# A change to a kernel

A Trainium2 kernel in raw Bass. Each change is traced through the code before it is run; then its result is given, and at the end why.

## The inputs

The reference program's inputs, by name, type and shape:

~~~text
x: float32 [32, 256, 256]
ctx_1024: float32 [32, 256, 256]
L0_attn_norm_w: float32 [256]
L0_attn_norm_b: float32 [256]
L0_attn_qkv_w: float32 [768, 256]
L0_attn_qkv_b: float32 [768]
L0_attn_proj_w: float32 [256, 256]
L0_attn_proj_b: float32 [256]
L0_xattn_ifgate_w: float32 [16, 768]
L0_xattn_ifgate_b: float32 [16]
L0_xattn_outnorm_w: float32 [256]
L0_ffn_router_w: float32 [8, 256]
L0_ffn_w1: float32 [8, 512, 256]
L0_ffn_b1: float32 [8, 512]
L0_ffn_w2: float32 [8, 256, 512]
L0_ffn_b2: float32 [8, 256]
L1_attn_time_mix_k: float32 [1, 1, 256]
L1_attn_time_mix_v: float32 [1, 1, 256]
L1_attn_time_mix_r: float32 [1, 1, 256]
L1_attn_time_decay: float32 [256]
L1_attn_time_first: float32 [256]
L1_attn_Wk: float32 [256, 256]
L1_attn_Wv: float32 [256, 256]
L1_attn_Wr: float32 [256, 256]
L1_attn_Wo: float32 [256, 256]
L1_xattn_Wq: float32 [256, 256]
L1_xattn_bq: float32 [256]
L1_xattn_Wk: float32 [256, 256]
L1_xattn_bk: float32 [256]
L1_xattn_Wv: float32 [256, 256]
L1_xattn_bv: float32 [256]
L1_xattn_Wo: float32 [256, 256]
L1_xattn_bo: float32 [256]
L1_ffn_W_in: float32 [256, 1024]
L1_ffn_b_in: float32 [1024]
L1_ffn_W_out: float32 [1024, 256]
L1_ffn_b_out: float32 [256]
~~~

## The kernel

This version passes the check below. Parts that the changes do not touch are left out, as marked.

~~~python
import concourse.bass as bass
from concourse import mybir
from contextlib import ExitStack
FP = mybir.dt.float32
BF = mybir.dt.bfloat16
ALU = mybir.AluOpType
ACT = mybir.ActivationFunctionType
AX = mybir.AxisListType
B, S, D = 32, 256, 256
P = 128
NT = B * S // P
TB = S // P
DC = D // P
PAIR = 2
TRIPS = B // PAIR
# ... lines 16 to 301 left out
LANES4 = 4
GROUPS = B // LANES4
HEADS = 8
HD = D // HEADS
CAP = 15.0
QUAD = 4
QUADS = B * HEADS // QUAD
COLS = 3 * P
PARTS = 3
def layer0_mlstm(nc, t, d, bank):
    ctx = ExitStack()
    with ctx:
        sb = lambda n, shape, dt=FP: ctx.enter_context(nc.sbuf_tensor("b_" + n, shape, dt))
        s = {"pre": sb("pre", [P, 2, GROUPS, S]), "queries": nc.dram_tensor("queries", (B, P, DC, S), FP).ap(), "part": sb("part", [P, PARTS]), "minus": sb("minus", [P, LANES4, HEADS, P], BF),
# ... lines 316 to 318 left out
def mlstm_gates(nc, t, d, bank, s):
    ctx = ExitStack()
    with ctx:
# ... lines 322 to 338 left out
        def _(sp):
# ... lines 340 to 352 left out
            for g in range(GROUPS):
# ... lines 354 to 356 left out
                if g + 2 < GROUPS:
                    load(g + 2)
            for k in range(2):
                for j in LANES:
                    sp.wait_ge(stored[k][j], 16 * GROUPS // 2)
# ... lines 362 to 373 left out
        def _(dve):
# ... lines 375 to 392 left out
            for g in range(GROUPS):
# ... lines 394 to 403 left out
        def _(pe):
# ... lines 405 to 429 left out
            for g in range(GROUPS):
                if g + 1 < GROUPS:
# ... lines 432 to 434 left out
        def _(act):
# ... lines 436 to 449 left out
            for g in range(GROUPS):
                if g + 1 < GROUPS:
                    turned(g + 1)
                squash(g)
def mlstm_heads(nc, t, d, bank, s):
    ctx = ExitStack()
    with ctx:
        sem = signals(nc, ctx, "b_")
        sb = lambda n, shape, dt=FP: ctx.enter_context(nc.sbuf_tensor("b_" + n, shape, dt))
        R4 = range(QUAD)
# ... lines 460 to 475 left out
                 "sq", "small", "q_in", "rms_ln", "rms", "scale", "y", "yg", "x_done", "took_wait")
        (soft0, soft_ready, chain, top3_ready, gT_raw, gT_ready, mT_raw, em0, em_ready, c_free, dd_raw, decay_ready, sc_raw, sm_ready, pv_raw, oT_ready,
         bt_raw, o_ready, sq_ready, small, q_in, rms_ln, rms_ready, scale_ready, y_ready, yg_ready, x_done, took_wait) = (sem(n) for n in names)
        c_in = [sem(f"c_in{k}") for k in range(2)]
        SC, DD, O, DEN = bank[0:4], bank[4:6], bank[6], bank[7]
        LOADS, PREP, NORM = 48, 10, 7
        late = slice(S, COLS)
        by_lane = lambda a: a.rearrange("p (n j r) -> p n j r", n=TB, j=LANES4)[:, :, :, 0:HEADS]
        wide = lambda a: a[:, 0:COLS].rearrange("p (x y) -> p x y", x=3)[:, 0:3:2, :]
        heads_of = lambda a: a.rearrange("p n (h e) -> p n h e", h=HEADS)
        dens_of = lambda a: a[:, :, D:COLS].rearrange("p n (r x) -> p n x r", r=QUAD)[:, :, 0:2, :]
        by_c = lambda a: a.rearrange("p n (c r) -> p n c r", c=2)
        block = ctx.enter_context(nc.Block())
        @block.sync
        def _(sp):
            for b in range(B):
                if b > 1:
                    sp.wait_ge(pv_raw, 2 * (b - 1))
                for dst, src in ((qT, s["queries"]), (cT, d["ctxT"]), (cn, d["ctx"])):
                    sp.dma_start(dst[b % 2][:], src[b]).then_inc(c_in[b % 2], 16)
        @block.gpsimd
        def _(pool):
            for b in range(B):
                values = o[b % 2][:, :, 0:D]
                x = t["X"][:, b * TB:(b + 1) * TB, :]
                pool.wait_ge(o_ready, 2 * (b + 1))
                nc.gpsimd.tensor_tensor(sq[:], values, values, ALU.mult).then_inc(sq_ready, 1)
                pool.wait_ge(scale_ready, b + 1)
                nc.gpsimd.tensor_tensor(heads_of(y[:]), heads_of(values), scale[:, :, :, None].to_broadcast([P, TB, HEADS, HD]), ALU.mult).then_inc(y_ready, 1)
                pool.wait_ge(y_ready, b + 1)
                nc.gpsimd.tensor_tensor(yg[:], y[:], gain[:, None, :].to_broadcast([P, TB, D]), ALU.mult).then_inc(yg_ready, 1)
                pool.wait_ge(yg_ready, b + 1)
                nc.gpsimd.tensor_tensor(x, yg[:], x, ALU.add).then_inc(x_done, 1)
        @block.scalar
        def _(act):
            act.preload_act_table_set("natural_log_exp_and_others")
            def softplus(g):
                if g:
                    act.wait_ge(chain, PREP * g)
                nc.scalar.activation(soft[:], s["pre"][:, 1, g, :], ACT.Exp, scale=-CAP).then_inc(soft0, 1)
                act.wait_ge(soft0, g + 1)
                nc.scalar.activation(soft[:], soft[:], ACT.Ln, bias=1.0).then_inc(soft_ready, 1)
            def exp(q, r):
                act.wait_ge(dd_raw, q * QUAD + r + 1)
                if q:
                    act.wait_ge(sm_ready, (q - 1) * QUAD + r + 1)
                g, j, h = q // 8, q // 2 % LANES4, QUAD * (q % 2) + r
                if q % 8 == 0 and r == 0:
                    act.wait_ge(gT_ready, g + 1)
                own = lambda n: gT[g % 2][:, n, j, h:h + 1]
                nc.scalar.activation(decay[r][:, 0:S], DD[r % 2][:, 0:S], ACT.Exp, bias=own(0))
                nc.scalar.activation(decay[r][:, late], DD[r % 2][:, late], ACT.Exp, bias=own(1)).then_inc(decay_ready, 1)
            def gathered(b):
                act.wait_ge(pv_raw, 2 * (b + 1))
                if b:
                    act.wait_ge(bt_raw, 2 * b)
                turned = b % LANES4 == 2 and b // LANES4 + 1 < GROUPS
                if b % LANES4 == 0:
                    act.wait_ge(mT_raw, b // LANES4 + 1)
                if turned:
                    act.wait_ge(gT_raw, b // LANES4 + 2)
                nc.scalar.activation(oT[:, 0:2, :], O[:].rearrange("p (c s) -> p c s", c=2), ACT.Copy).then_inc(oT_ready, 1)
                nc.scalar.activation(oT[:, 2, :], DEN[:, 0:S], ACT.Copy).then_inc(oT_ready, 1)
                if b % LANES4 == 0:
                    if b > LANES4:
                        act.wait_ge(q_in, b - LANES4)
                    nc.scalar.activation(em[b // LANES4 % 2][:], by_lane(DEN[:, S:2 * S]), ACT.Exp, scale=-1.0).then_inc(em0, 1)
                if turned:
                    nc.scalar.activation(gT[(b // LANES4 + 1) % 2][:], by_lane(DEN[:, S:2 * S]), ACT.Copy).then_inc(gT_ready, 1)
            def back(b):
                if b > 1:
                    act.wait_ge(y_ready, b - 1)
                for n in range(TB):
                    act.wait_ge(bt_raw, 2 * b + n + 1)
                    nc.scalar.activation(o[b % 2][:, n, :], DD[n][:, 0:COLS], ACT.Copy).then_inc(o_ready, 1)
            def root(b):
                act.wait_ge(q_in, b + 1)
                nc.scalar.activation(rms[:], rms[:], ACT.Ln, scale=1.0 / HD, bias=tiny[:]).then_inc(rms_ln, 1)
                act.wait_ge(rms_ln, b + 1)
                nc.scalar.activation(rms[:], rms[:], ACT.Exp, scale=-0.5).then_inc(rms_ready, 1)
# ... lines 556 to 571 stand in the diff
        @block.tensor
        def _(pe):
            def distances(q, r):
                b, c = q // 2, q % 2
                j, h, out = b % LANES4, QUAD * c + r, DD[r % 2]
# ... lines 577 to 584 stand in the diff
                nc.tensor.matmul(out[:, 0:COLS], minus[:, j, h, :], top3[b // LANES4 % 2][:], start=True, stop=False)
                nc.tensor.matmul(wide(out), t["identb"][:], t["maskneg"][:].rearrange("p (x y) -> p x y", x=2), start=False, stop=True).then_inc(dd_raw, 1)
            def scores(q):
                b, c = q // 2, q % 2
                if c == 0:
                    pe.wait_ge(c_in[b % 2], (b // 2 + 1) * LOADS)
                if q:
                    pe.wait_ge(sm_ready, q * QUAD)
                key, query = cT[b % 2], qT[b % 2]
                for r in R4:
                    part = slice(32 * r, 32 * r + 32)
                    nc.tensor.matmul(SC[r][:, 0:S], key[part, c, 0:P], query[part, c, :], start=True, stop=True)
                for r in R4:
                    part = slice(32 * r, 32 * r + 32)
                    nc.tensor.matmul(SC[r][:, late], key[part, c, P:S], query[part, c, P:S], start=True, stop=True).then_inc(sc_raw, 1)
            def values(q):
                b, c = q // 2, q % 2
                pe.wait_ge(sm_ready, (q + 1) * QUAD)
                if c == 0 and b:
# ... lines 604 to 609 stand in the diff
                        h = QUAD * c + r
                        out = O[32 * r:32 * r + 32, c * S + n * P:(c + 1) * S]
                        nc.tensor.matmul(out, cn[b % 2][:, n, h * HD:(h + 1) * HD], x, start=n == 0, stop=n == 1)
                    for r in R4:
                        x = sm[c][r][:, 0:S] if n == 0 else sm[c][r][:, late]
                        out = DEN[32 * r:32 * r + 32, n * P:S]
                        last = nc.tensor.matmul(out, pick[:, c, :], x, start=n + c == 0, stop=n + c == 2)
                last.then_inc(pv_raw, 1)
                if c and b % LANES4 == 2 and b // LANES4 + 1 < GROUPS:
                    own_term(b // LANES4 + 1)
                if c and b % LANES4 == 0:
                    pe.wait_ge(chain, PREP * (b // LANES4) + 4)
                    pe.wait_ge(gT_ready, b // LANES4 + 1)
                    for n in range(TB):
                        last = nc.tensor.transpose(DEN[:, S + n * P:S + (n + 1) * P], gm[:, n * P:(n + 1) * P], t["ident"][:])
                    last.then_inc(mT_raw, 1)
            def own_term(g):
                pe.wait_ge(chain, PREP * g + 2)
                if g:
                    pe.wait_ge(em0, g)
                for n in range(TB):
                    last = nc.tensor.transpose(DEN[:, S + n * P:S + (n + 1) * P], gg[:, n * P:(n + 1) * P], t["ident"][:])
                last.then_inc(gT_raw, 1)
# ... lines 633 to 652 stand in the diff
                if 0 <= q - 1 < QUADS:
                    values(q - 1)
        @block.vector
        def _(dve):
            part_col = lambda n: sign[:, n:n + 1]
            def prepare(g, part):
                ch = Chain(dve, chain, 0, 0, PREP * g + (0, 4, 7)[part])
                if part == 0:
                    dve.wait_ge(soft_ready, g + 1)
                    if g:
                        dve.wait_ge(gT_raw, g)
                    ch.did(nc.vector.tensor_tensor_scan(cum[:], one[:], soft[:], 0.0, ALU.mult, ALU.subtract)).see()
                    ch.did(nc.vector.scalar_tensor_tensor(gg[:], s["pre"][:, 0, g, :], CAP, cum[:], ALU.mult, ALU.subtract)).see()
                    ch.did(nc.vector.tensor_tensor_scan(top[:], zero[:], gg[:], -1e30, ALU.add, ALU.max)).see()
                    if g:
                        dve.wait_ge(mT_raw, g)
                    ch.did(nc.vector.tensor_tensor(gm[:], top[:], cum[:], ALU.add))
                if part == 1:
                    ch.did(nc.vector.tensor_copy(hi[:], top[:])).see()
                    ch.did(nc.vector.tensor_tensor(rest[:], top[:], hi[:], ALU.subtract)).see()
                    ch.did(nc.vector.tensor_copy(mid[:], rest[:])).see()
                if part == 2:
                    ch.did(nc.vector.tensor_tensor(lo[:], rest[:], mid[:], ALU.subtract))
                    ch.did(nc.vector.tensor_scalar(y0[:], hi[:], part_col(0), None, ALU.mult)).see()
                    ch.did(nc.vector.scalar_tensor_tensor(y1[:], mid[:], part_col(1), y0[:], ALU.mult, ALU.add)).see()
                    if g > 1:
                        dve.wait_ge(dd_raw, 8 * QUAD * (g - 1))
                    nc.vector.scalar_tensor_tensor(top3[g % 2][:, 0:S], lo[:], part_col(2), y1[:], ALU.mult, ALU.add)
                    nc.vector.scalar_tensor_tensor(top3[g % 2][:, late], lo[:, P:S], part_col(2), y1[:, P:S], ALU.mult, ALU.add).then_inc(top3_ready, 1)
            def weigh(q):
                if q > 1:
                    dve.wait_ge(pv_raw, q - 1)
                for r in R4:
                    dve.wait_ge(sc_raw, q * QUAD + r + 1)
                    dve.wait_ge(decay_ready, q * QUAD + r + 1)
                    nc.vector.scalar_tensor_tensor(sm[q % 2][r][:], SC[r][:, 0:COLS], float(HD) ** -0.5, decay[r][:], ALU.mult, ALU.mult).then_inc(sm_ready, 1)
            def norm(b):
                ch = Chain(dve, small, NORM, b)
                j, g = b % LANES4, b // LANES4
                dve.wait_ge(o_ready, 2 * (b + 1))
                ch.did(nc.vector.tensor_scalar(by_c(den[:]), dens_of(o[b % 2]), 5e-5, None, ALU.add))
                ch.did(nc.vector.tensor_scalar(by_c(neg[:]), dens_of(o[b % 2]), -1.0, 5e-5, ALU.mult, ALU.add)).see()
                ch.did(nc.vector.tensor_tensor(den[:], den[:], neg[:], ALU.max)).see()
                dve.wait_ge(em_ready, g + 1)
                ch.did(nc.vector.tensor_tensor(den[:], den[:], em[g % 2][:, :, j, :], ALU.max)).see()
                ch.did(nc.vector.reciprocal(rden[:], den[:])).see()
                dve.wait_ge(sq_ready, b + 1)
                ch.did(nc.vector.tensor_reduce(ss[:], heads_of(sq[:]), AX.X, ALU.add))
                ch.did(nc.vector.tensor_tensor(rden2[:], rden[:], rden[:], ALU.mult)).see()
                ch.end()
                if b:
                    dve.wait_ge(scale_ready, b)
# ... lines 705 to 727 stand in the diff
EFC = EF // P
GROUP_ROWS = 2 * P
GROUP_TILES = GROUP_ROWS // P
MAX_GROUPS = B * S // GROUP_ROWS
SLOT_GROUPS = 2 * B * S // GROUP_ROWS + EX
CHOSEN = 2
EXPERT_ROWS = B * S + GROUP_ROWS
def layer0_experts(nc, t, d, bank):
    ctx = ExitStack()
    with ctx:
        sb = lambda n, shape, dt=FP: ctx.enter_context(nc.sbuf_tensor("c_" + n, shape, dt))
        s = {"prob": sb("prob", [P, CHOSEN, NT]), "slot": sb("slot", [P, CHOSEN, NT], mybir.dt.uint32),
             "expert": sb("expert", [P, SLOT_GROUPS], mybir.dt.int32), "start": sb("start", [P, SLOT_GROUPS], mybir.dt.int32),
             "end_row": sb("end_row", [P, EX], mybir.dt.int32),
             "w2": sb("w2", [P, EX, EFC, D]), "b1": sb("b1", [P, EX, EFC]), "b2": sb("b2", [P, EX, D]),
             "rows": nc.dram_tensor("expert_rows", (EX * EXPERT_ROWS, D), FP).ap(), "y": nc.dram_tensor("slot_y", (SLOT_GROUPS * GROUP_ROWS, D), FP).ap()}
        route_tokens(nc, t, d, bank, s)
        run_experts(nc, t, d, bank, s)
        collect_slots(nc, t, s)
def route_tokens(nc, t, d, bank, s):
    ctx = ExitStack()
    with ctx:
        sem = signals(nc, ctx, "cr_")
        sb = lambda n, shape, dt=FP: ctx.enter_context(nc.sbuf_tensor("cr_" + n, shape, dt))
        TT, WIDE, RING = 4, 4 * P, 4
        N = NT // TT
        U32 = mybir.dt.uint32
        router, earlier, ones = sb("router", [P, DC, EX]), sb("earlier", [P, P]), sb("ones", [P, P])
        number, group_number, group_start = sb("number", [P, EX]), sb("group_number", [P, SLOT_GROUPS]), sb("group_start", [P, MAX_GROUPS])
        z = [sb(f"z{k}", [P, TT, D]) for k in range(RING)]
        zT = [sb(f"zT{k}", [P, DC, WIDE]) for k in range(2)]
        lg, best, place = sb("lg", [P, TT, EX]), sb("best", [P, TT, EX]), sb("place", [P, TT, EX], U32)
        placef = sb("placef", [P, CHOSEN, TT])
        took = sb("took", [P, CHOSEN, NT, EX])
        both = [sb(f"both{k}", [P, TT, EX]) for k in range(2)]
        past = [sb(f"past{k}", [P, TT + 1, EX]) for k in range(2)]
        mine, slotf = sb("mine", [P, CHOSEN, TT, EX]), sb("slotf", [P, CHOSEN, NT])
        slot_row = sb("slot_row", [P, CHOSEN, NT], U32)
        origin, count, above, groups, end, base, delta = (sb(n, [P, EX]) for n in ("origin", "count", "above0", "groups", "end", "base", "delta"))
        above, inside, reach, weighed = sb("above", [P, EX, MAX_GROUPS]), sb("inside", [P, SLOT_GROUPS, EX]), sb("reach", [P, SLOT_GROUPS, EX]), sb("weighed", [P, SLOT_GROUPS, EX])
        group_row, expertf, startf, oneE = sb("group_row", [P, SLOT_GROUPS]), sb("expertf", [P, SLOT_GROUPS]), sb("startf", [P, SLOT_GROUPS]), sb("oneE", [P, EX])
        compact, compactf = sb("compact", [P, CHOSEN, NT, EX]), sb("compactf", [P, CHOSEN, NT])
        zero = sb("zero", [P, GROUP_TILES, D])
        (w_in, big_in, zero_set, z_ready, zT_raw, zT_ready, lg_raw, lg_ready, steps, both_ready, past_ready, rank_raw, slot_ready, total_raw, last_ready, exp_ready, zero_out) = (
            sem(n) for n in ("w_in", "big_in", "zero", "z", "zT_raw", "zT", "lg_raw", "lg", "steps", "both", "past", "rank_raw", "slot", "total", "last", "exp", "zero_out"))
        sent = [sem(f"sent{k}") for k in range(RING)]
        prob = s["prob"]
        H, L, RANK, TOTAL = bank[0:DC], bank[DC], bank[DC + 1], bank[DC + 2]
        LOADS = ((router, "crouter"), (number, "cnumber"), (earlier, "cearlier"), (ones, "cones"), (group_number, "cgroup"), (group_start, "cstart"))
        by_tile = lambda a, n: a[:, None, :].to_broadcast([P, n, EX])
        block = ctx.enter_context(nc.Block())
        @block.sync
        def _(sp):
            for dst, src in LOADS:
                sp.dma_start(dst[:], d[src]).then_inc(w_in, 16)
            for dst, src in ((s["w2"], "cw2"), (s["b1"], "cb1"), (s["b2"], "cb2")):
                sp.dma_start(dst[:], d[src]).then_inc(big_in, 16)
            sp.wait_ge(zero_set, 1)
            sp.wait_ge(last_ready, 1)
            for e in range(EX):
                r = sp.value_load(s["end_row"][0:1, e:e + 1], min_val=0, max_val=EX * EXPERT_ROWS - GROUP_ROWS)
                sp.dma_start(s["rows"][bass.ds(r, GROUP_ROWS)].rearrange("(n p) d -> p n d", p=P), zero[:]).then_inc(zero_out, 16)
            sp.wait_ge(zero_out, 16 * EX)
            sp.wait_ge(big_in, 48)
        @block.gpsimd
        def _(pool):
            nc.gpsimd.memset(zero[:], 0.0).then_inc(zero_set, 1)
            for i in range(N):
                pool.wait_ge(slot_ready, i + 1)
                for n in range(TT):
                    for k in range(CHOSEN):
                        pool.indirect_dma_start(s["rows"], bass.IndirectOffsetOnAxis(ap=slot_row[:, k, i * TT + n:i * TT + n + 1], axis=0),
                                                z[i % RING][:, n, :], None).then_inc(sent[i % RING], 16)
            for k in range(RING):
                pool.wait_ge(sent[k], 16 * CHOSEN * TT * (N // RING))
        @block.tensor
        def _(pe):
            def turn(i):
                pe.wait_ge(z_ready, (i + 1) * TT)
                if i:
# ... lines 808 to 1092 left out
def layer1_rwkv(nc, t, d, bank):
    ctx = ExitStack()
    with ctx:
# ... lines 1096 to 1100 left out
        before = [sb(f"before{m}", [P, DC, D]) for m in "kvr"]
# ... lines 1102 to 1121 left out
        both = lambda a: a[:, None, :, :].to_broadcast([P, 2, DC, S])
        block = ctx.enter_context(nc.Block())
        INIT, CONSTS, WEIGHTS = 6, 6 + DC, 6 * DC
        known = lambda b: 0 <= b < B
# ... lines 1126 to 1136 left out
        def _(act):
# ... lines 1138 to 1186 left out
            for b in range(B + 1):
# ... lines 1188 to 1201 left out
        def _(pe):
# ... lines 1203 to 1244 left out
            for b in range(-1, B + 1):
# ... lines 1246 to 1255 left out
        def _(dve):
# ... lines 1257 to 1321 left out
            for b in range(B + 2):
# ... lines 1323 to 1334 left out
def layer1_stablemax(nc, t, d, bank):
    ctx = ExitStack()
    with ctx:
# ... lines 1338 to 1341 left out
        STEPS = B * QUADS4
# ... lines 1343 to 1370 left out
        known = lambda b: 0 <= b < B
        @block.sync
        def _(sp):
            for dst, src in ((wq, "ewq"), (wk, "ewk"), (wv, "ewv"), (wo, "ewo"), (cols, "ecols"), (mask, "emask"), (bo, "ebo")):
                sp.dma_start(dst[:], d[src]).then_inc(w_in, 16)
            for b in range(B):
# ... lines 1377 to 1380 left out
        def _(pool):
# ... lines 1382 to 1386 left out
            for b in range(B + 1):
                if b < B:
# ... lines 1389 to 1400 left out
        def _(act):
# ... lines 1402 to 1427 left out
            for b in range(-1, B + 1):
# ... lines 1429 to 1441 left out
        def _(pe):
# ... lines 1443 to 1535 left out
            for b in range(-1, B + 2):
# ... lines 1537 to 1566 left out
        def _(dve):
# ... lines 1568 to 1615 left out
            for b in range(-1, B + 2):
# ... lines 1617 to 1645 left out
def layer1_ffn(nc, t, d, bank):
    ctx = ExitStack()
    with ctx:
# ... lines 1649 to 1651 left out
        hidden = nc.dram_tensor("hidden", (B, P, FC, S), FP).ap()
# ... lines 1653 to 1849 left out
def ffn_down(nc, t, d, bank, s, hidden):
    ctx = ExitStack()
    with ctx:
# ... lines 1853 to 1870 left out
        def _(pool):
            nc.gpsimd.partition_all_reduce(topall[:], s["top"][:], P, ALL_MAX).then_inc(all_ready, 1)
            with pool.Fori(0, B) as b:
# ... lines 1874 to 1892 left out
        def _(dve):
# ... lines 1894 to 1919 left out
            dve.wait_ge(x_done, B + PAIR)
# ... lines 1921 to 1941 left out
        bank = [t["psum"][:, k, :] for k in range(8)]
# ... lines 1943 to 1948 left out
def kernel(**inputs):
# ... lines 1950 to 1976 left out
    data = {
        "x": a["x"].reshape(B * S, D),
# ... lines 1979 to 1989 left out
        "ctx": a["ctx_1024"].reshape(B, TB, P, D).transpose(0, 2, 1, 3),
        "ctxT": a["ctx_1024"].transpose(0, 2, 1).reshape(B, DC, P, S).transpose(0, 2, 1, 3),
# ... lines 1992 to 2009 left out
    out = nc.dram_tensor("out_dram", (B * S, D), FP, kind="ExternalOutput").ap()
    build(nc, d, out)
    r = run_bass_kernel_spmd(nc, [arrays], core_ids=[0])
    return r.results[0]["out_dram"].reshape(B, S, D)
~~~

## The check

Each version is built for the chip and then run in the instruction-level simulator with its race detector on. The run must end, and the outputs must be finite and agree with the reference within bounds. A version can fail by a data race, a semaphore race, a deadlock, NaN or inf, wrong values, a read of memory that it has not written, or a refusal by the build. The simulator fills memory that was never written with NaN and refuses most reads of bytes that still belong to an earlier tile. The race detector takes semaphore waits and drains, with what follows from them, as order. Queue order serves between TensorE's matmuls and transposes, except in the row-tile case below; on another engine it does not order a compute instruction's write after an earlier compute instruction's read, whatever the distance. It also counts as data races, when nothing orders them, two engines on one PSUM bank and 32-partition quadrant, reads included; two matmuls from different row tiles of one tiling mode into one bank and quadrant; and two Pool instructions in which different Q7 cores both read or both write the same 16 partitions, the cores being counted from each operand's start partition. A wait on an engine's compute instruction covers its earlier compute instructions. Most reads of SBUF or PSUM bytes last written under another tensor's name are refused, padding included.

## Change 1, to the kernel above

~~~diff
--- before.py
+++ after.py
@@ -556,16 +556,16 @@
             softplus(0)
             act.wait_ge(gT_raw, 1)
             nc.scalar.activation(gT[0][:], by_lane(DEN[:, S:2 * S]), ACT.Copy).then_inc(gT_ready, 1)
-            for q in range(QUADS + 6):
+            for q in range(QUADS + 8):
                 b, c = q // 2, q % 2
                 for r in R4:
                     if r == 2 and c and 0 <= b - 1 < B:
-                        back(b - 1)
+                        gathered(b - 1)
+                    if r == 2 and not c and 0 <= b - 2 < B:
+                        back(b - 2)
                     if q < QUADS:
                         exp(q, r)
-                if not c and 0 <= b - 1 < B:
-                    gathered(b - 1)
-                if not c and 0 <= b - 2 < B:
+                if c and 0 <= b - 2 < B:
                     root(b - 2)
                 if q % 8 == 0 and q // 8 + 1 < GROUPS:
                     softplus(q // 8 + 1)
@@ -577,8 +577,8 @@
                 if r < 2:
                     if q:
                         pe.wait_ge(decay_ready, (q - 1) * QUAD + r + 3)
-                elif c and b:
-                    pe.wait_ge(o_ready, 2 * (b - 1) + r - 1)
+                elif not c and b > 1:
+                    pe.wait_ge(o_ready, 2 * (b - 2) + r - 1)
                 else:
                     pe.wait_ge(decay_ready, q * QUAD + r - 1)
                 pe.wait_ge(top3_ready, b // LANES4 + 1)
@@ -604,6 +604,8 @@
                     pe.wait_ge(oT_ready, 2 * b)
                     if (b - 1) % LANES4 == 0:
                         pe.wait_ge(em0, (b - 1) // LANES4 + 1)
+                    if (b - 1) % LANES4 == 2 and (b - 1) // LANES4 + 1 < GROUPS:
+                        pe.wait_ge(gT_ready, (b - 1) // LANES4 + 2)
                 for n in range(TB):
                     for r in R4:
                         x = sm[c][r][:, 0:S] if n == 0 else sm[c][r][:, late]
@@ -633,20 +635,19 @@
             def back(b):
                 pe.wait_ge(oT_ready, 2 * (b + 1))
                 for n in range(TB):
-                    if b + 1 < B:
-                        pe.wait_ge(decay_ready, (2 * (b + 1) + 1) * QUAD + n + 1)
+                    pe.wait_ge(decay_ready, min(2 * (b + 2) * QUAD + n + 1, QUADS * QUAD))
                     for k in range(3):
                         last = nc.tensor.transpose(DD[n][:, k * P:(k + 1) * P], oT[:, k, n * P:(n + 1) * P], t["ident"][:])
                     last.then_inc(bt_raw, 1)
             own_term(0)
-            for q in range(QUADS + 2):
+            for q in range(QUADS + 3):
                 b, c = q // 2, q % 2
                 if q < QUADS:
                     distances(q, 0)
                     distances(q, 1)
                     scores(q)
-                if c and 0 <= b - 1 < B:
-                    back(b - 1)
+                if not c and 0 <= b - 2 < B:
+                    back(b - 2)
                 if q < QUADS:
                     distances(q, 2)
                     distances(q, 3)
@@ -705,23 +706,23 @@
                 nc.vector.tensor_tensor(rms[:], ss[:], rden2[:], ALU.mult).then_inc(q_in, 1)
             for part in range(3):
                 prepare(0, part)
-            for q in range(QUADS + 8):
+            for q in range(QUADS + 10):
                 b, c, k = q // 2, q % 2, q % 8
                 g = q // 8
                 if q < QUADS:
                     weigh(q)
                     if g + 1 < GROUPS and 2 <= k <= 4:
                         prepare(g + 1, k - 2)
-                if not c and 0 <= b - 1 < B and (b - 1) % LANES4 == 0:
+                if c and 0 <= b - 1 < B and (b - 1) % LANES4 == 0:
                     e = em[(b - 1) // LANES4 % 2]
                     dve.wait_ge(em0, (b - 1) // LANES4 + 1)
                     nc.vector.tensor_scalar(e[:], e[:], 5e-5, None, ALU.add).then_inc(em_ready, 1)
-                if not c and 0 <= b - 2 < B:
+                if c and 0 <= b - 2 < B:
                     norm(b - 2)
-                if c and 0 <= b - 2 < B:
-                    dve.wait_ge(rms_ready, b - 1)
+                if not c and 0 <= b - 3 < B:
+                    dve.wait_ge(rms_ready, b - 2)
                     nc.vector.tensor_tensor(scale[:], rms[:], rden[:], ALU.mult).then_inc(scale_ready, 1)
-                if not c and 0 <= b - 3 < B:
+                if c and 0 <= b - 3 < B:
                     dve.wait_ge(x_done, b - 2)
                     update_stats(nc, t, (b - 3) * TB, took_wait)
 EX, EF = 8, 512
~~~

### Trace

Step 1. The diff, hunk by hunk.
- ACT loop: trip count 70 to 72. `gathered(b - 1)` moves to odd q at r == 2, `back(b - 2)` to even q at r == 2, `root(b - 2)` to odd q. Touches O, DEN, oT, em, gT, DD, o, rms.
- `distances`: the o_ready wait for r 2, 3 moves from odd q with b to even q with b > 1, count `2 * (b - 2) + r - 1`. Banks DD[0], DD[1].
- `values`: a new gT_ready wait when (b-1)%4 == 2. Bank DEN.
- PE `back`: wait becomes `min(2 * (b + 2) * QUAD + n + 1, QUADS * QUAD)`; the call goes to even q with b-2; trip count 67.
- DVE loop: em add, norm and update_stats at odd q, scale at even q with b-3; trip count 74.

Step 2. Constants: B = 32, QUAD = 4, QUADS = 64, GROUPS = 8. For batch b', gathered/back/root on ACT stood at q = 2b'+2, 2b'+3, 2b'+4 and now stand at 2b'+3, 2b'+4, 2b'+5. PE back(b') goes from 2b'+3 to 2b'+4. DVE norm, scale, stats go from 2b'+4, 2b'+5, 2b'+6 to 2b'+5, 2b'+6, 2b'+7.

Step 3. Do DD banks get overwritten before ACT has read them? At q = 4 PE issues distances(4,0) and (4,1), scores(4), then back(0). For n = 0 it waits decay_ready 2*2*4+1 = 17, which is exp(4,0), the last reader of DD[0]; n = 1 waits 18, exp(4,1). Then distances(4,2) waits o_ready 1 and distances(4,3) waits 2, the two copies of ACT back(0). At q = 5, distances(5,0) waits decay_ready 4*4+3 = 19, exp(4,2), and distances(5,2) takes the else branch: 5*4+1 = 21, exp(5,0). At q = 0 and 2 no back is issued, and `b > 1` sends both to the else branch. Middle trip q = 20, b = 10: back(8) waits 81 and 82, distances wait o_ready 17 and 18. Every count names the bank's last reader.

Step 4. Does the tail keep that? q = 64 issues back(30), with min(257, 256) = 256, all exps. q = 66 issues back(31), again 256, which says nothing of ACT back(30) reading DD. PE back(31) also waits `oT_ready, 2 * (b + 1)` = 64, given by gathered(31) at ACT q = 65, issued after ACT back(30) at q = 64. The check says a wait on an engine's compute instruction covers its earlier compute instructions, so the read is ordered. Trip count 67 reaches q = 66; ACT reaches 71 and needs root(31) at 67.

Step 5. oT is one buffer. gathered(b') waits bt_raw 2b', the transposes of back(b'-1), issued on PE at q = 2b'+2, before ACT's q = 2b'+3. PE back(b') waits oT_ready 2(b'+1). Both directions are held. For b' = 0 there is no earlier reader.

Step 6. Can O or DEN collide between PE and ACT? gathered(b') now runs at q = 2b'+3 between exp(q,1) and exp(q,2). In that trip PE reaches values(2b'+2) after distances(q,3), whose wait is only decay_ready q*4+2, exp(q,1), issued before gathered. So distances no longer protect DEN, and values must wait itself. `oT_ready, 2 * b` covers the two copies. The third read is em when b' is a multiple of 4: em0 waits. The other is the gT copy when b'%4 == 2: the new line waits `gT_ready, (b - 1) // LANES4 + 2`. For b' = 2, b = 3, the count is 2: one increment before the loop, one from gathered(2). For b' = 26, count 8, seven turns plus the first. For b' = 30, 30//4+1 = 8 fails both sides' test, so neither waits nor copies. The bank is free when values writes.

Step 7. DEN's upper half. values(2b'+1) issues own_term or the mT transposes after pv_raw; gathered waits gT_raw or mT_raw before its first activation, so ACT does not read while PE writes. The mT transposes wait gT_ready m+1 (gathered(4m-2), ACT q = 8m-1; PE q = 8m+2). own_term(m+1) waits em0 m+1 (gathered(4m), ACT q = 8m+3; PE q = 8m+6). No accumulation group is open there: the c = 1 matmuls of DEN are finished, and the next values starts with start=True.

Step 8. Is gT ready for its readers? exp(8m,0) waits gT_ready m+1; gathered(4m-2) is at ACT q = 8m-1, earlier in the queue, and waits PE's own_term at q = 8m-2. The gT half it rewrites was last read by exps of group m-2, at q = 8m-9; ACT has since waited sm_ready, which DVE raises after decay_ready of those, so the overwrite is ordered.

Step 9. Deadlock around odd q. ACT gathered at q needs values(q-2), issued by PE in trip q-1. That needs sm_ready (q-1)*4, weigh(q-2), and in that trip o_ready from ACT back at q-1. All precede ACT's q. The mT_raw in it needs chain 10m+4, produced before group m began. weigh(q) waits exp(q,3) behind gathered, and gathered does not wait on weigh(q).

Step 10. Deadlock around even q. ACT back(b-2) needs PE back, which needs exp(q,1), issued ahead of it, scores(q) with sm_ready 4q from weigh(q-1), and gathered(b-2) at q-1. PE distances(q,2) waits only that ACT back. ACT exp(q,2) comes after. No circle. DVE prepare(m+1, 0) at q = 8m+2 waits mT_raw m+1 from PE in the same trip; PE needs only sm_ready 4q and ACT back there, both independent of prepare.

Step 11. The o and Pool path. ACT back(b') at 2b'+4 waits y_ready b'-1, from scale(b'-2) at DVE q = 2b'+2, fed by root(b'-2) at ACT q = 2b'+1. That comes in time. norm(b') at DVE q = 2b'+5 waits o_ready 2b'+2 (ACT q = 2b'+4), sq_ready b'+1 (Pool after x(b'-1), whose scale is at 2b'+4), and em_ready, added at q = 8m+3 against 8m+5 for b' = 4m.

Step 12. root(b') at ACT q = 2b'+5 waits q_in b'+1 from norm in the same DVE trip, after weigh(q), whose exps ACT issued before root. Scale at q = 2b'+6 waits `rms_ready, b - 2` = b'+1: right for b = b'+3. em reuse: gathered(4m) waits q_in 4m-4, norm(4m-5), the last reader of that half.

Step 13. DVE reuse of rden, den, rms: the order was norm(k+1), stats(k), scale(k+1), norm(k+2), and it is the same now. norm's reciprocal follows waits on its own chain, issued after scale(k), which cover that read; rms is rewritten after scale_ready. x_done wait b-2 matches batch b-3. The last trips, norm(31) at 67, scale(31) at 68, stats(31) at 69, fit in 74. The inside of update_stats is left out; its call order is unchanged.

Step 14. Weighing. The shift moves all three engines by one trip, with counts that match at start, middle and end. The riskiest new access is PE's values writing DEN while ACT still copies gT from it; the added `gT_ready, (b - 1) // LANES4 + 2` closes it. Next is back(31) over DD, closed by oT_ready 64. No fault was met; the forecast is a pass, with some doubt for unseen lines.

Verdict before the run: it passes the check (chance of passing: 92 in 100).

### Result

The version passed the check. It also gave the right result on a Trainium2 chip.

## Why change 1 passed

A near version failed with a data race:

~~~text
PsumBankConflict: PSUM bank conflict (core 0): PE WRITE(bank) and the earlier Activation READ(bank) both use PSUM bank 7, partitions 0-31, and nothing orders them: the earlier instruction is Activation instruction #386 and engine PE is only synchronized with Activation instructions through #385.
Prior Instruction I-2759 : ACT Activation out=[dt.float32@b_gT1_set:[[64, 128], [1, 64]]] in=[dt.float32@bank_set+3840:[[4096, 128], [32, 8], [1, 8]], 0, 1, 0] func=ActivationFunctionType.Copy  update:S[b_gT]++1
[cut]
~~~

From that version to this one:

~~~diff
--- before.py
+++ after.py
@@ -605,4 +605,6 @@
                     if (b - 1) % LANES4 == 0:
                         pe.wait_ge(em0, (b - 1) // LANES4 + 1)
+                    if (b - 1) % LANES4 == 2 and (b - 1) // LANES4 + 1 < GROUPS:
+                        pe.wait_ge(gT_ready, (b - 1) // LANES4 + 2)
                 for n in range(TB):
                     for r in R4:
@@ -634,6 +636,5 @@
                 pe.wait_ge(oT_ready, 2 * (b + 1))
                 for n in range(TB):
-                    if b + 2 < B:
-                        pe.wait_ge(decay_ready, 2 * (b + 2) * QUAD + n + 1)
+                    pe.wait_ge(decay_ready, min(2 * (b + 2) * QUAD + n + 1, QUADS * QUAD))
                     for k in range(3):
                         last = nc.tensor.transpose(DD[n][:, k * P:(k + 1) * P], oT[:, k, n * P:(n + 1) * P], t["ident"][:])
~~~

The place most easily broken is bank 7, `DEN`, at the end of `gathered(2)`. ACT there issues two `oT` copies and then a third read, `nc.scalar.activation(gT[(b // LANES4 + 1) % 2][:], by_lane(DEN[:, S:2 * S]), ACT.Copy)`. PE's next writer is `values(6)` (b = 3).

Its `pe.wait_ge(oT_ready, 2 * b)` asks for 6, which the second copy of `gathered(2)` supplies. The third read is later and uncovered. `distances(7, 3)` reaches only decay_ready 30, `exp(7, 1)`, issued before `gathered(2)`.

The added `pe.wait_ge(gT_ready, (b - 1) // LANES4 + 2)` asks for 2: one increment before the loop, one from this copy.

The near version lacks that wait. Its message names the copy into `b_gT1_set` as #386, reading bank 7, with PE synchronized only through #385, likely the `DEN` copy into `oT`. The PE instruction is not printed; it is likely the first `DEN` matmul of `values(6)`.

Before the change, `gathered(2)` ran at q = 6. At q = 7 PE waited o_ready 5 and 6 in `distances`, from ACT's `back(2)`, issued after the gT copy.

The rule is one engine at a time per bank and 32-partition quadrant, different columns included. The Trainium skill's PSUM page states it; the message reports one unordered pair on bank 7, partitions 0-31, and does not print PE's columns.

The trace in hindsight. The forecast was right, and step 6 decided it: it recomputed the lost protection, the third read and the counts 2 and 8.

Step 6 says of `distances(q,3)` that its "wait is only decay_ready q*4+2"; it also has the `top3_ready` wait, which DVE raises and which does not cover ACT's gT copy, so the conclusion stands.

Step 10 holds two false statements. "PE distances(q,2) waits only that ACT back": it also has `pe.wait_ge(top3_ready, b // LANES4 + 1)`. "PE needs only sm_ready 4q and ACT back there": trip 8m+2 also waits decay_ready, oT_ready and top3_ready, and the mT transposes wait chain 10m+4 and gT_ready m+1. All come from earlier work than `prepare(m+1, 0)`, so no circle follows.

Step 13 left the inside of `update_stats` unseen; the result settles that doubt, and the chip run gave the right values.

To carry over. When a PSUM read moves to a later trip on ACT, list every read of that bank in the moved function, conditional ones included. Check that the next PE write is ordered after the last of them, for example by a wait on it or on a later ACT compute instruction, since waits elsewhere that used to cover it may no longer do so.
